# Multi-head graph attention with edge features, followed by node normalisation

A Trainium2 kernel in raw Bass, and a series of changes to it. Each change is traced through the code, then its result is given.

The tensor engine builds key/value and query tables for all nodes. Groups of 512 edges then pass through a software pipeline: gpsimd gathers `kv` rows by source node into a ring of 16 slots, and the scalar engine builds `pick_t`, which picks each edge's query row from a window of 80 nodes by matmul. The vector engine multiplies queries, edge features and keys, sums and clips the scores and weighs the values, while the scalar engine takes exponentials. Segment sums go through PSUM into `acc_t`, and finished nodes are divided, normalised and stored, partly while edges still stream. Ordering between engines comes from explicit semaphores, and a general branch handles edge lists that do not fit the window.

## The inputs

The reference program's inputs, by name, type and shape:

~~~text
x: float32 [6250, 96]
src: int32 [100000]
dst: int32 [100000]
edge_attr_96: float32 [100000, 96]
L0_gnn_Wq: float32 [96, 96]
L0_gnn_bq: float32 [96]
L0_gnn_Wk: float32 [96, 96]
L0_gnn_bk: float32 [96]
L0_gnn_We: float32 [96, 96]
L0_gnn_be: float32 [96]
L0_gnn_Wv: float32 [96, 96]
L0_gnn_bv: float32 [96]
~~~

## The kernel

This version passes the check below. Parts that the changes do not touch are left out, as marked.

~~~python
import math
from contextlib import ExitStack
import numpy as np
import concourse.bass as bass
from concourse import mybir
F32 = mybir.dt.float32
BF16 = mybir.dt.bfloat16
I32 = mybir.dt.int32
U32 = mybir.dt.uint32
ALU = mybir.AluOpType
ACT = mybir.ActivationFunctionType
AX_X = mybir.AxisListType.X
P = 128
N_NODES, N_EDGES = 6250, 100000
HEADS, HEAD_DIM = 8, 12
DIM = HEADS * HEAD_DIM
SUMS = DIM + HEADS
EPS_Z, EPS_NORM, CLIP = 1e-6, 1e-5, 5.0
GROUP_TILES = 4
GROUP = GROUP_TILES * P
GROUPS = -(-N_EDGES // GROUP)
TILES = -(-N_EDGES // P)
EDGES_PADDED = GROUPS * GROUP
PAIRS = GROUPS // 2
QUAD = 4
QUADS = GROUPS // QUAD
WINDOW = 80
EARLY = 9
GROUPS_IN_FLIGHT = 2
NODE_TILES = -(-N_NODES // P)
TABLE_TILES = NODE_TILES + 1
TABLE_ROWS = TABLE_TILES * P
STAGE = 10
STAGES = TABLE_TILES // STAGE
RING_TILES, UNITS_IN_RING = 20, 4
UNIT_FIRST = [*(t + u for t in range(0, TABLE_TILES, 10) for u in (0, 6)), TABLE_TILES]
UNITS = len(UNIT_FIRST) - 1
KVQ = 3 * DIM
X_PARTS = 10
X_PARTS_FROM, X_PARTS_EVERY = 16, 4
SPAN = 512
SPANS = -(-(N_NODES + 1) // SPAN)
ACC_NODES = SPANS * SPAN
FINAL_TILES = 4
STEP_NODES = FINAL_TILES * P
LAST_TILES = 3
FIRST_TILES = [*range(0, NODE_TILES - LAST_TILES, FINAL_TILES), NODE_TILES - LAST_TILES, NODE_TILES]
STEPS = len(FIRST_TILES) - 1
FINAL_RING = 3
KV_RING, EA_RING, REL_RING, QWIN_RING, PICK_RING, MSG_RING = 16, 8, 8, 8, 4, 4
QE_RING = 3
EARLY_UNPACED = 13
PRODUCTS_AHEAD, PACED_BY_PRODUCTS = 4, 13 * GROUP_TILES
LEAD_FIRST, LEAD_LEAST, LEAD_FALLS_EVERY, LEAD_IMPLIES_SLOT = 13, 4, 8, 12
GENERAL, WINDOWED, STREAMED = 0, 1, 2
IN_RANGE = "the least of node numbers below N_NODES, and of N_NODES where edges are padded"
FINISHED_AFTER = [math.ceil(N_EDGES / GROUP * math.sqrt(first * P / N_NODES) + 0.4) for first in FIRST_TILES[1:STEPS]]
TURNED, WEIGHED, SUMMED, ADDED = 2, 3, 5, 5
LAG_TRANSPOSE, LAG_DIVIDE, LAG_RSTD, LAG_SHIFT, LAG_NORMALISE = 7, 7, 8, 9, 10
STREAMED_STEPS = sum(after + LAG_NORMALISE < GROUPS + ADDED for after in FINISHED_AFTER)
def tiles_of(group):
    return min(GROUP_TILES, TILES - group * GROUP_TILES)
def lead(group):
    return max(LEAD_LEAST, LEAD_FIRST - max(0, group - KV_RING) // LEAD_FALLS_EVERY)
def edges_in(tile):
    return min(P, N_EDGES - tile * P)
def steps_at(group, lag, streamed):
    return [s for s in range(STREAMED_STEPS) if FINISHED_AFTER[s] + lag == group] if streamed else []
def node_bank(step, streamed):
    return (FINISHED_AFTER[step] if streamed and step < STREAMED_STEPS else step) % 2
def in_drain(step, streamed):
    return streamed and step >= STREAMED_STEPS - 1
def steps_left(streamed):
    return range(STREAMED_STEPS if streamed else 0, STEPS)
def tiles_in(step):
    return FIRST_TILES[step + 1] - FIRST_TILES[step]
def stores_of(step):
    first, n = FIRST_TILES[step], tiles_in(step)
    whole = min(n, N_NODES // P - first)
    return [(0, whole, P)] * (whole > 0) + [(whole, 1, N_NODES % P)] * (whole < n)
def stores_before(step):
    return sum(len(stores_of(s)) for s in range(step % FINAL_RING, step, FINAL_RING))
def build(nc, xT, x_rows, src_cols, dst_cols, dst_rows, eaT, weights, biases, ones, out):
# ... lines 84 to 97 left out
    kv_table = nc.dram_tensor("kv_table", [TABLE_ROWS, 2 * DIM], F32).ap()
    q_table = nc.dram_tensor("q_table", [TABLE_ROWS, DIM], F32).ap()
    rel_rows_dram = nc.dram_tensor("rel_rows_dram", [GROUPS, GROUP], BF16).ap()
    base_dram = nc.dram_tensor("base_dram", [GROUPS], F32).ap()
    span_dram = nc.dram_tensor("span_dram", [GROUPS], F32).ap()
    with ExitStack() as ctx:
        def sb(name, shape, dt):
            return ctx.enter_context(nc.sbuf_tensor(name, shape, dt))
        def two_banks(name):
            return ctx.enter_context(nc.psum_tensor(name, [P, 2, 512], F32))
        def sem(name):
            return ctx.enter_context(nc.semaphore(name))
# ... lines 110 to 205 left out
        t_copy = sem("t_copy")
        d_table = [sem(f"d_table{i}") for i in range(UNITS_IN_RING)]
        x_tr = sem("x_tr")
        x_copy = sem("x_copy")
        x_mm = sem("x_mm")
        x_kv = sem("x_kv")
        r_chain = sem("r_chain")
        r_store = sem("r_store")
        r_rel = sem("r_rel")
        r_load = sem("r_load")
        r_cols = sem("r_cols")
        r_ready = sem("r_ready")
        e_kv = [sem(f"e_kv{i}") for i in range(GROUPS_IN_FLIGHT)]
        e_ea = [sem(f"e_ea{i}") for i in range(EA_RING)]
        e_rel = [sem(f"e_rel{i}") for i in range(REL_RING)]
        e_qwin = [sem(f"e_qwin{i}") for i in range(QWIN_RING)]
        e_dist = sem("e_dist")
        e_pt = sem("e_pt")
        e_e = sem("e_e")
        e_q = sem("e_q")
        e_kq = sem("e_kq")
        e_copy = sem("e_copy")
        e_qe = sem("e_qe")
        e_turn = sem("e_turn")
        e_sum = sem("e_sum")
# ... lines 231 to 248 left out
        f_tr = sem("f_tr")
        f_z = sem("f_z")
        f_div = sem("f_div")
        f_hx = sem("f_hx")
        f_stats = sem("f_stats")
        f_moments = sem("f_moments")
        f_log = sem("f_log")
        f_rstd = sem("f_rstd")
        f_shift = sem("f_shift")
        f_y = sem("f_y")
        f_y_last = sem("f_y_last")
        f_out = [sem(f"f_out{i}") for i in range(FINAL_RING)]
        def landing_of(group):
            return e_kv[group % GROUPS_IN_FLIGHT]
        def landed(group):
            tiles = sum(tiles_of(g) for g in range(group % GROUPS_IN_FLIGHT, group + 1, GROUPS_IN_FLIGHT))
            return e_kv[group % GROUPS_IN_FLIGHT], 16 * tiles
        def node_sums(step, streamed):
            bank = ps_eq[step - (STREAMED_STEPS - 1)] if in_drain(step, streamed) else ps_seg[node_bank(step, streamed)]
            return bank[:, WINDOW:WINDOW + FINAL_TILES * SUMS]
        early_cols = EARLY * GROUP_TILES
        kv_store = kv_table.rearrange("(t p) d -> p t d", p=P)
        q_store = q_table.rearrange("(t p) d -> p t d", p=P)
        def path_of(eng):
            eng.wait_ge(r_ready, 1)
            return eng.value_load(path_i[0:1, 0:1], min_val=GENERAL, max_val=STREAMED)
        def bases_of(engine, quad):
            return nc.values_load_multi_w_load_instructions(
                base_i[0:1, quad * QUAD:(quad + 1) * QUAD], engines=[engine], min_val=0, max_val=N_NODES,
                skip_runtime_bounds_check_because=IN_RANGE)[1]
        def all_tables_stored(eng):
            for i in range(UNITS_IN_RING):
                eng.wait_ge(d_table[i], 32 * len(range(i, UNITS, UNITS_IN_RING)))
        def by_path(eng, path, windowed, general):
            with eng.If(path == STREAMED):
                windowed(True)
            with eng.Else():
                with eng.If(path == WINDOWED):
                    windowed(False)
                with eng.Else():
                    general()
        block = ctx.enter_context(nc.Block())
        @block.sync
        def _(sp):
            sp.dma_start(src_idx[:, 0:early_cols], src_cols[:, 0:early_cols]).then_inc(l_src_early, 16)
            sp.dma_start(w_all[0:DIM, :], weights).then_inc(l_w, 16)
            for i in range(STAGES):
                cols = slice(i * STAGE * P, (i + 1) * STAGE * P)
                sp.dma_start(x_t[0:DIM, cols], xT[:, cols]).then_inc(l_x[i], 16)
                if i == 0:
                    sp.wait_ge(c_zero_w, 1)
                    sp.dma_start(w_all[DIM:DIM + 1, :], biases).then_inc(l_w, 16)
                    sp.dma_start(src_idx[:, early_cols:], src_cols[:, early_cols:]).then_inc(l_src, 16)
            sp.wait_ge(r_chain, 6)
            sp.dma_start(base_dram.rearrange("(n j) -> n j", j=2), row_min[:]).then_inc(r_store, 16)
# ... lines 304 to 318 left out
            def load_features(group):
                slot = group % EA_RING
                sp.dma_start(ea[0:DIM, slot, :], eaT[:, group * GROUP:(group + 1) * GROUP]).then_inc(e_ea[slot], 16)
            def load_rows(group):
                slot = group % REL_RING
                sp.dma_start(rel_bc[:, slot, :], rel_groups[group:group + 1, :].to_broadcast([WINDOW, GROUP])
                             ).then_inc(e_rel[slot], 16)
            def load_window(group, base):
                sp.dma_start(q_win[0:WINDOW, group % QWIN_RING, :], q_table[bass.ds(base, WINDOW), :]
                             ).then_inc(e_qwin[group % QWIN_RING], 16)
# ... lines 329 to 333 left out
            def store_result(step):
                slot = step % FINAL_RING
                if step < STEPS - 1:
                    sp.wait_ge(f_y, step + 1)
                else:
                    sp.wait_ge(f_y_last, tiles_in(step))
                for tile, n, rows in stores_of(step):
                    first = (FIRST_TILES[step] + tile) * P
                    sp.dma_start(out[first:first + (n - 1) * P + rows, :].rearrange("(t p) d -> p t d", p=rows),
                                 y[0:rows, slot, tile:tile + n, :]).then_inc(f_out[slot], 16)
            def all_stored():
                for slot in range(FINAL_RING):
                    sp.wait_ge(f_out[slot], 16 * sum(len(stores_of(s)) for s in range(slot, STEPS, FINAL_RING)))
            def windowed(streamed):
                all_tables_stored(sp)
                stored = 0
                sp.wait_ge(c_zero, 3)
                for quad in range(QUADS):
                    for group, base in enumerate(bases_of(mybir.EngineType.SP, quad), quad * QUAD):
                        if group >= EA_RING:
                            sp.wait_ge(e_dist, group - REL_RING + 1)
                            load_rows(group)
                            sp.wait_ge(e_q, group - EA_RING + 1)
                            load_features(group)
                        load_window(group, base)
                    while (streamed and stored < STREAMED_STEPS
                           and FINISHED_AFTER[stored] + LAG_NORMALISE < QUAD * (quad - 2)):
                        store_result(stored)
                        stored += 1
                for step in range(stored, STEPS):
                    store_result(step)
                all_stored()
            def general():
                for slot in range(EA_RING):
                    sp.wait_ge(e_ea[slot], 16)
                    sp.wait_ge(e_rel[slot], 16)
                with sp.Fori(0, GROUPS) as group:
                    sp.wait_ge(g_free, group + 1)
                    sp.dma_start(ea[0:DIM, 0, 0:GROUP], eaT[:, bass.ds(group * GROUP, GROUP)]).then_inc(g_ea, 16)
                for step in range(STEPS):
                    store_result(step)
                all_stored()
            with sp.If(path == GENERAL):
                general()
            with sp.Else():
                with sp.If(path == WINDOWED):
                    windowed(False)
                with sp.Else():
                    windowed(True)
        @block.gpsimd
        def _(pool):
            nc.gpsimd.memset(ident[:], 0.0).then_inc(c_id0, 1)
            pool.wait_ge(c_id0, 1)
            nc.gpsimd.affine_select(out=ident[:], in_=ident[:], compare_op=ALU.not_equal, fill=1.0, base=0,
                                    pattern=[[-1, P]], channel_multiplier=1).then_inc(c_ident, 1)
            nc.gpsimd.iota(iota_i[:], pattern=[[1, SPAN]], base=0, channel_multiplier=0).then_inc(c_iota, 1)
            nc.gpsimd.iota(part_i[:], pattern=[[1, 1]], base=0, channel_multiplier=1).then_inc(c_iota, 1)
            def gather(rows, table, group, t, semaphore):
                tile = group * GROUP_TILES + t
                n = edges_in(tile)
                pool.indirect_dma_start(rows[0:n, :], None, table,
                                        bass.IndirectOffsetOnAxis(ap=src_idx[0:n, tile:tile + 1], axis=0)
                                        ).then_inc(semaphore, 16)
            def room_for(group):
                if group >= GROUPS_IN_FLIGHT:
                    pool.wait_ge(*landed(group - GROUPS_IN_FLIGHT))
            def gather_early(groups):
                for group in groups:
                    room_for(group)
                    for t in range(GROUP_TILES):
                        made = min((group * GROUP_TILES + t) * 5 // 4 - EARLY_UNPACED, TABLE_TILES // 2)
                        if made > 0:
                            pool.wait_ge(t_mm, made)
                        gather(kv[:, group, t, 0:DIM], x_rows, group, t, landing_of(group))
            def keep_pace(group, t):
                round_ = group - lead(group)
                if group * GROUP_TILES + t < PACED_BY_PRODUCTS:
                    pool.wait_ge(x_mm, min(2 * EARLY, PRODUCTS_AHEAD + (group - EARLY) * GROUP_TILES + t))
                if t == 1 and round_ >= ADDED:
                    pool.wait_ge(e_acc, round_ - ADDED + 1)
                if t == 2 and round_ + 1 >= 0:
                    pool.wait_ge(e_qe, round_ + 2)
                if t == 3 and round_ + 1 >= TURNED:
                    pool.wait_ge(e_kq, round_ + 1 - TURNED + 1)
            pool.wait_ge(l_src_early, 16)
            gather_early(range(EARLY - 1))
            path = path_of(pool)
            gather_early(range(EARLY - 1, EARLY))
            pool.wait_ge(l_src, 16)
            def windowed(streamed):
                all_tables_stored(pool)
                for group in range(EARLY, GROUPS):
                    slot = group % KV_RING
                    if group >= KV_RING and lead(group - 1) >= LEAD_IMPLIES_SLOT:
                        pool.wait_ge(e_msg, group - KV_RING + 1)
                    room_for(group)
                    for t in range(tiles_of(group)):
                        keep_pace(group, t)
                        gather(kv[:, slot, t, :], kv_table, group, t, landing_of(group))
            def general():
                all_tables_stored(pool)
                pool.wait_ge(l_dst, 16)
                pool.wait_ge(x_kv, 2 * EARLY)
                with pool.Fori(0, GROUPS) as group:
                    pool.wait_ge(g_free, group + 1)
                    cols = bass.ds(group * GROUP_TILES, GROUP_TILES)
                    nc.gpsimd.tensor_copy(g_src[:], src_idx[:, cols]).then_inc(g_idx, 1)
                    nc.gpsimd.tensor_copy(g_dst[:], dst_idx[:, cols]).then_inc(g_idx, 1)
                    pool.wait_ge(g_idx, group * 2 + 2)
                    pool.sem_inc(g_step, 1)
                    for t in range(GROUP_TILES):
                        pool.indirect_dma_start(
                            kv[:, 0, t, :], None, kv_table,
                            bass.IndirectOffsetOnAxis(ap=g_src[:, t:t + 1], axis=0)).then_inc(g_gather, 16)
                        pool.indirect_dma_start(
                            g_q[:, t, :], None, q_table,
                            bass.IndirectOffsetOnAxis(ap=g_dst[:, t:t + 1], axis=0)).then_inc(g_gather, 16)
            by_path(pool, path, windowed, general)
        @block.scalar
        def _(act):
            act.dma_start(rows_i[:], dst_rows).then_inc(l_rows, 16)
            act.dma_start(x_t[DIM:DIM + 1, :], ones[0:1, :]).then_inc(c_xones, 16)
            act.dma_start(dst_idx[:], dst_cols).then_inc(l_dst, 16)
            act.dma_start(early_t[DIM:DIM + 1, :, :], ones[0:1, 0:2 * GROUP]).then_inc(c_ones, 16)
            nc.scalar.preload_act_table_set("natural_log_exp_and_others")
            for pair in range(TABLE_TILES // 2):
                tile = 2 * pair
                if tile in UNIT_FIRST[UNITS_IN_RING:]:
                    u = UNIT_FIRST.index(tile) - UNITS_IN_RING
                    act.wait_ge(d_table[u % UNITS_IN_RING], 32 * (u // UNITS_IN_RING + 1))
                act.wait_ge(t_mm, pair + 1)
                nc.scalar.copy(node_stage[:, tile % RING_TILES:tile % RING_TILES + 2, :], ps_table[pair % 4][:, :, 0:KVQ]
                               ).then_inc(t_copy, 1)
            def early_kv(group):
                for half in range(2):
                    act.wait_ge(x_mm, 2 * group + half + 1)
                    nc.scalar.copy(kv[:, group, 2 * half:2 * half + 2, :],
                                   ps_early_kv[(2 * group + half) % 4][:, 0:4 * DIM].rearrange(
                                       "p (t d) -> p t d", t=2)).then_inc(x_kv, 1)
            act.wait_ge(c_zero, 3)
            act.dma_start(ea[DIM:DIM + 1, :, :], ones[0:1, 0:EA_RING * GROUP]).then_inc(c_ones_ea, 16)
            for group in range(EARLY):
                early_kv(group)
            act.wait_ge(c_float, 2)
            path = path_of(act)
            def load_x_by_node(part):
                tiles = slice(part * TABLE_TILES // X_PARTS, (part + 1) * TABLE_TILES // X_PARTS)
                act.dma_start(x_n[:, tiles, :], x_rows.rearrange("(t p) d -> p t d", p=P)[:, tiles, :]
                              ).then_inc(l_xn, 16)
            def make_pick_t(group):
                n = tiles_of(group) * P
                slot, b = group % REL_RING, group % 2
                act.wait_ge(e_rel[slot], 16 * (group // REL_RING + 1))
                nc.scalar.activation(distance[:, b, 0:n], rel_bc[:, slot, 0:n], ACT.Abs,
                                     bias=neg_part[0:WINDOW, :]).then_inc(e_dist, 1)
                act.wait_ge(e_dist, group + 1)
                nc.scalar.activation(pick_t[0:WINDOW, group % 3, 0:n], distance[:, b, 0:n], ACT.Relu,
                                     bias=1.0, scale=-1.0).then_inc(e_pt, 1)
            def copy_features(group):
                n = tiles_of(group) * P
                act.wait_ge(e_e, group + 1)
                nc.scalar.copy(e_t[:, group % 2, 0:n], ps_eq[2 * group % 3][0:DIM, 0:n]).then_inc(e_copy, 1)
            def exponentials(group):
                n = tiles_of(group)
                act.wait_ge(e_clip, group + 1)
                nc.scalar.activation(weight[:, 0:n, :], clipped[:, group % 2, 0:n, :], ACT.Exp).then_inc(e_weight, 1)
                nc.scalar.activation(msg[:, group % MSG_RING, 0:n, DIM:SUMS], clipped[:, group % 2, 0:n, :], ACT.Exp
                                     ).then_inc(e_exp, 1)
            def deviations(step):
                s, n = step % FINAL_RING, tiles_in(step)
                act.wait_ge(f_moments, FIRST_TILES[step + 1])
                nc.scalar.activation(log_var[:, s, 0:n], moments[:, s, 0:n, 1], ACT.Ln, bias=eps_norm[:]
                                     ).then_inc(f_log, 1)
                act.wait_ge(f_log, step + 1)
                nc.scalar.activation(rstd[:, s, 0:n], log_var[:, s, 0:n], ACT.Exp, scale=-0.5).then_inc(f_rstd, 1)
            def normalise(step):
                s, n = step % FINAL_RING, tiles_in(step)
                act.wait_ge(f_shift, step + 1)
                if step >= FINAL_RING:
                    act.wait_ge(f_out[s], 16 * stores_before(step))
                for t in range(n):
                    last = nc.scalar.activation(y[:, s, t, :], h[:, s, t, :], ACT.Identity,
                                                bias=shift[:, s, t:t + 1], scale=rstd[:, s, t:t + 1])
                last.then_inc(f_y, 1)
            def finish_nodes(steps):
                for step in steps:
                    deviations(step)
                    if step < STEPS - 1:
                        normalise(step)
            def windowed(streamed):
                make_pick_t(0)
                for group in range(TURNED + 1):
                    make_pick_t(group + 1)
                    copy_features(group)
                for group in range(GROUPS + ADDED - TURNED):
                    if group + TURNED + 2 < GROUPS:
                        make_pick_t(group + TURNED + 2)
                    if group + TURNED + 1 < GROUPS:
                        copy_features(group + TURNED + 1)
                    if group < GROUPS:
                        exponentials(group)
                    part, between = divmod(group - X_PARTS_FROM, X_PARTS_EVERY)
                    if 0 <= part < X_PARTS and between == 0:
                        load_x_by_node(part)
                    for step in steps_at(group + TURNED, LAG_RSTD, streamed):
                        deviations(step)
                    for step in steps_at(group + TURNED, LAG_NORMALISE, streamed):
                        normalise(step)
                finish_nodes(steps_left(streamed))
            def general():
                for part in range(X_PARTS):
                    load_x_by_node(part)
                with act.Fori(0, GROUPS) as group:
                    act.wait_ge(g_clip, group + 1)
                    nc.scalar.activation(msg[:, 0, :, DIM:SUMS], clipped[:, 0], ACT.Exp).then_inc(g_exp, 1)
                finish_nodes(range(STEPS))
            by_path(act, path, windowed, general)
        @block.vector
        def _(dve):
# ... lines 553 to 557 left out
            dve.wait_ge(r_chain, 1)
            nc.vector.tensor_reduce(row_min[:], rows_f, axis=AX_X, op=ALU.min).then_inc(r_chain, 1)
            nc.vector.tensor_reduce(row_max[:], rows_f, axis=AX_X, op=ALU.max).then_inc(r_chain, 1)
            dve.wait_ge(r_chain, 3)
# ... lines 562 to 577 left out
            nc.vector.tensor_copy(base_i[:], base_all[0:1, :]).then_inc(r_cols, 1)
            nc.vector.tensor_reduce(span_max[:], span_row[:], axis=AX_X, op=ALU.max).then_inc(r_cols, 1)
            for step in range(STREAMED_STEPS):
                nc.vector.tensor_reduce(least_after[:, step:step + 1], base_all[0:1, FINISHED_AFTER[step] + 1:GROUPS],
                                        axis=AX_X, op=ALU.min).then_inc(r_cols, 1)
            dve.wait_ge(r_cols, 4 + STREAMED_STEPS)
            nc.vector.tensor_scalar(fits[:], span_max[:], float(WINDOW), None, ALU.is_lt).then_inc(r_cols, 1)
            nc.vector.tensor_scalar(step_end[:], iota[0:1, 1:1 + STREAMED_STEPS], float(STEP_NODES),
                                    float((NODE_TILES - LAST_TILES) * P), ALU.mult, ALU.min).then_inc(r_cols, 1)
            dve.wait_ge(r_cols, 6 + STREAMED_STEPS)
            nc.vector.tensor_tensor(room[:], least_after[:], step_end[:], ALU.subtract).then_inc(r_cols, 1)
            dve.wait_ge(r_cols, 7 + STREAMED_STEPS)
            nc.vector.tensor_reduce(room_min[:], room[:], axis=AX_X, op=ALU.min).then_inc(r_cols, 1)
            dve.wait_ge(r_cols, 8 + STREAMED_STEPS)
            nc.vector.tensor_scalar(streams[:], room_min[:], 0.0, 1.0, ALU.is_ge, ALU.add).then_inc(r_cols, 1)
# ... lines 593 to 601 left out
            def early_copy(group):
                dve.wait_ge(x_tr, group + 1)
                if group >= 2:
                    dve.wait_ge(x_mm, 2 * (group - 2) + 2)
                nc.vector.tensor_copy(early_t[0:DIM, group % 2, :], ps_early_t[group % 2][0:DIM, :]
                                      ).then_inc(x_copy, 1)
            for group in range(EARLY):
                early_copy(group)
            dve.wait_ge(x_copy, EARLY)
            nc.vector.tensor_copy(window_iota, iota[:, 0:WINDOW]).then_inc(c_window, 1)
            dve.wait_ge(c_acc, 1)
            dve.wait_ge(c_window, 1)
            path = path_of(dve)
            def make_pick(group):
                n = tiles_of(group)
                if group >= ADDED - WEIGHED + 1:
                    dve.wait_ge(e_acc, group - (ADDED - WEIGHED))
                dve.wait_ge(e_weight, group + 1)
                rel = rel_f[:, group * GROUP_TILES:group * GROUP_TILES + n]
                nc.vector.tensor_tensor(pick[:, group % PICK_RING, 0:n, :],
                                        window_iota.unsqueeze(1).to_broadcast([P, n, WINDOW]),
                                        rel.unsqueeze(2).to_broadcast([P, n, WINDOW]), ALU.is_equal)
            def queries_times_features(group):
                n = tiles_of(group) * P
                dve.wait_ge(e_copy, group + 1)
                dve.wait_ge(e_q, group + 1)
                nc.vector.tensor_tensor(qe_t[:, group % QE_RING, 0:n], e_t[:, group % 2, 0:n],
                                        ps_eq[(2 * group + 1) % 3][0:DIM, 0:n], ALU.mult).then_inc(e_qe, 1)
            def times_keys(group):
                n, slot = tiles_of(group), group % KV_RING
                dve.wait_ge(*landed(group))
                if group < EARLY:
                    dve.wait_ge(x_kv, 2 * group + 2)
                dve.wait_ge(e_turn, group + 1)
                nc.vector.tensor_tensor(kq[:, group % 2, 0:n, :], kv[:, slot, 0:n, 0:DIM],
                                        ps_qe[group % 2][:, 0:n * DIM].rearrange("p (t d) -> p t d", t=n),
                                        ALU.mult).then_inc(e_kq, 1)
            def sum_heads(group):
                n = tiles_of(group)
                dve.wait_ge(e_kq, group + 1)
                nc.vector.tensor_reduce(score[:, group % 2, 0:n, :],
                                        kq[:, group % 2, 0:n, :].rearrange("p t (h d) -> p t h d", h=HEADS),
                                        axis=AX_X, op=ALU.add).then_inc(e_sum, 1)
            def clip(group):
                n = tiles_of(group)
                dve.wait_ge(e_sum, group + 1)
                nc.vector.tensor_scalar(clipped[:, group % 2, 0:n, :], score[:, group % 2, 0:n, :],
                                        CLIP, -CLIP, ALU.min, ALU.max).then_inc(e_clip, 1)
            def weigh_v(group):
                n = tiles_of(group)
# ... lines 652 to 659 left out
            def accumulate(group):
                if group % QUAD == 0:
                    bases.update(enumerate(bases_of(mybir.EngineType.DVE, group // QUAD), group))
                if group >= GROUPS - (ADDED - WEIGHED):
                    dve.wait_ge(e_acc, group)
                dve.wait_ge(e_seg, group + 1)
                window = acc_t[:, bass.ds(bases[group], WINDOW)]
                nc.vector.tensor_tensor(window, window, ps_seg[group % 2][0:SUMS, 0:WINDOW], ALU.add
                                        ).then_inc(e_acc, 1)
            def heads(a):
                return a.rearrange("p t (h d) -> p t h d", h=HEADS)
            def divisors(step, streamed):
                n, s = tiles_in(step), step % FINAL_RING
                dve.wait_ge(f_tr, step + 1)
                nc.vector.tensor_scalar(z_eps[:, s, 0:n, :], sums_in(step, streamed)[:, :, DIM:SUMS], EPS_Z, None, ALU.add
                                        ).then_inc(f_z, 1)
                dve.wait_ge(f_z, 2 * step + 1)
                nc.vector.reciprocal(z_inv[:, s, 0:n, :], z_eps[:, s, 0:n, :]).then_inc(f_z, 1)
# ... lines 678 to 696 left out
            def divide(step, streamed):
                divisors(step, streamed)
                quotients(step, streamed)
                statistics(step)
            def sums_in(step, streamed):
                n = tiles_in(step)
                return node_sums(step, streamed)[:, 0:n * SUMS].rearrange("p (t c) -> p t c", t=n)
            def shifts(step):
                n, s = tiles_in(step), step % FINAL_RING
                dve.wait_ge(f_rstd, step + 1)
                nc.vector.scalar_tensor_tensor(shift[:, s, 0:n], moments[:, s, 0:n, 0], -1.0, rstd[:, s, 0:n],
                                               ALU.mult, ALU.mult).then_inc(f_shift, 1)
# ... lines 709 to 723 left out
            def windowed(streamed):
                all_tables_stored(dve)
                for group in range(GROUPS + 1 if streamed else GROUPS + ADDED):
                    if group < GROUPS:
                        queries_times_features(group)
                    if TURNED <= group < GROUPS + TURNED:
                        times_keys(group - TURNED)
                    if WEIGHED <= group < GROUPS + WEIGHED:
                        make_pick(group - WEIGHED)
                    if TURNED <= group < GROUPS + TURNED:
                        sum_heads(group - TURNED)
                    if WEIGHED <= group < GROUPS + WEIGHED:
                        weigh_v(group - WEIGHED)
                    if TURNED <= group < GROUPS + TURNED:
                        clip(group - TURNED)
                    if group >= ADDED:
                        accumulate(group - ADDED)
                    if streamed and group == FINISHED_AFTER[0]:
                        dve.wait_ge(l_xn, 16 * X_PARTS)
                    for step in steps_at(group, LAG_DIVIDE, streamed):
                        divide(step, streamed)
                    for step in steps_at(group, LAG_SHIFT, streamed):
                        shifts(step)
                if streamed:
                    drain()
                else:
                    finish_nodes(steps_left(streamed), streamed)
            def drain():
# ... lines 752 to 770 left out
                normalise_last()
            def general():
                all_tables_stored(dve)
                dve.wait_ge(x_kv, 2 * EARLY)
                dve.sem_inc(g_free, 1)
                per_group = 6 + SPANS
                with dve.Fori(0, GROUPS) as group:
                    done = [0]
                    def then(instruction):
                        done[0] += 1
                        instruction.then_inc(g_chain, 1)
                        dve.wait_ge(g_chain, group * per_group + done[0])
                    cols = bass.ds(group * GROUP_TILES, GROUP_TILES)
                    then(nc.vector.tensor_copy(g_dst_f[:], dst_f[:, cols]))
                    dve.wait_ge(g_gather, group * (32 * GROUP_TILES) + 32 * GROUP_TILES)
                    then(nc.vector.tensor_tensor(kq[:, 0], g_q[:], kv[:, 0, :, 0:DIM], ALU.mult))
                    dve.wait_ge(g_e, group + 1)
                    then(nc.vector.tensor_tensor(kq[:, 1], kq[:, 0], ps_eq[0][:, 0:GROUP_TILES * DIM].rearrange(
                        "p (t d) -> p t d", t=GROUP_TILES), ALU.mult))
                    then(nc.vector.tensor_reduce(score[:, 0], heads(kq[:, 1]), axis=AX_X, op=ALU.add))
                    then(nc.vector.tensor_scalar(clipped[:, 0], score[:, 0], CLIP, -CLIP, ALU.min, ALU.max))
                    dve.sem_inc(g_clip, 1)
                    dve.wait_ge(g_exp, group + 1)
                    m = msg[:, 0]
                    then(nc.vector.tensor_tensor(
                        heads(m[:, :, 0:DIM]), heads(kv[:, 0, :, DIM:2 * DIM]),
                        m[:, :, DIM:SUMS].unsqueeze(3).to_broadcast([P, GROUP_TILES, HEADS, HEAD_DIM]), ALU.mult))
                    for span in range(SPANS):
                        for t in range(GROUP_TILES):
                            last = nc.vector.tensor_scalar(g_pick[:, t, :], iota[:], float(span * SPAN),
                                                           g_dst_f[:, t:t + 1], ALU.add, ALU.is_equal)
                        last.then_inc(g_pk, 1)
                        dve.wait_ge(g_seg, group * SPANS + (span + 1))
                        nodes = acc_t[:, span * SPAN:(span + 1) * SPAN]
                        then(nc.vector.tensor_tensor(nodes, nodes, ps_seg[0][0:SUMS, :], ALU.add))
                    dve.sem_inc(g_free, 1)
                dve.sem_inc(g_acc, 1)
                finish_nodes(range(STEPS), False)
            by_path(dve, path, windowed, general)
        @block.tensor
        def _(pe):
            pe.wait_ge(c_xones, 16)
            pe.wait_ge(c_wq, 1)
            for tile in range(TABLE_TILES):
                pair, half = divmod(tile, 2)
                if tile % STAGE == 0:
                    pe.wait_ge(l_x[tile // STAGE], 16)
                if half == 0 and pair >= 4:
                    pe.wait_ge(t_copy, pair - 3)
                last = nc.tensor.matmul(ps_table[pair % 4][:, half, 0:KVQ], x_t[:, tile * P:(tile + 1) * P], w_kvq,
                                        start=True, stop=True)
                if half == 1:
                    last.then_inc(t_mm, 1)
            pe.wait_ge(c_ident, 1)
            def early_transpose(group):
                pe.wait_ge(*landed(group))
                if group >= 2:
                    pe.wait_ge(x_copy, group - 1)
                for t in range(GROUP_TILES):
                    last = nc.tensor.transpose(ps_early_t[group % 2][0:DIM, t * P:(t + 1) * P],
                                               kv[:, group, t, 0:DIM], ident[:])
                last.then_inc(x_tr, 1)
            def early_products(group):
                pe.wait_ge(x_copy, group + 1)
                for half in range(2):
                    if 2 * group + half >= 4:
                        pe.wait_ge(x_kv, 2 * group + half - 3)
                    for j in range(2):
                        t = 2 * half + j
                        last = nc.tensor.matmul(ps_early_kv[(2 * group + half) % 4][:, j * 2 * DIM:(j + 1) * 2 * DIM],
                                                early_t[:, group % 2, t * P:(t + 1) * P], w_kv,
                                                start=True, stop=True)
                    last.then_inc(x_mm, 1)
            pe.wait_ge(t_copy, TABLE_TILES // 2)
            for group in range(EARLY + 1):
                if group < EARLY:
                    early_transpose(group)
                if group >= 1:
                    early_products(group - 1)
            pe.wait_ge(x_kv, 2 * EARLY)
            pe.wait_ge(c_ones_ea, 16)
            path = path_of(pe)
            def features_and_queries(group):
                n = tiles_of(group) * P
                slot = group % QWIN_RING
                pe.wait_ge(e_ea[slot], 16 * (group // EA_RING + 1))
                if group >= 2:
                    pe.wait_ge(e_qe, group - 1)
                nc.tensor.matmul(ps_eq[2 * group % 3][0:DIM, 0:n], w_e,
                                 ea[:, slot, 0:n], start=True, stop=True
                                 ).then_inc(e_e, 1)
                pe.wait_ge(e_qwin[slot], 16 * (group // QWIN_RING + 1))
                if group:
                    pe.wait_ge(e_copy, group)
                else:
                    pe.wait_ge(e_pt, 1)
                nc.tensor.matmul(ps_eq[(2 * group + 1) % 3][0:DIM, 0:n], q_win[:, slot, :], pick_t[:, group % 3, 0:n],
                                 start=True, stop=True).then_inc(e_q, 1)
            def turn(group):
                if group + TURNED >= GROUPS:
                    pe.wait_ge(e_qe, group + 1)
                if group >= 2:
                    pe.wait_ge(e_kq, group - 1)
                for t in range(tiles_of(group)):
                    last = nc.tensor.transpose(ps_qe[group % 2][:, t * DIM:(t + 1) * DIM],
                                               qe_t[:, group % QE_RING, t * P:(t + 1) * P], ident[0:DIM, 0:DIM])
                last.then_inc(e_turn, 1)
            def segment_sums(group, streamed):
                n = tiles_of(group)
                pe.wait_ge(e_msg, group + 1)
                if group >= 2:
                    pe.wait_ge(e_acc, group - 1)
                for step in steps_at(group, 2 + 2, streamed):
                    if not in_drain(step, streamed):
# ... lines 885 to 889 left out
            def sums_by_node(step, streamed):
                for t in range(tiles_in(step)):
                    tile = FIRST_TILES[step] + t
                    last = nc.tensor.transpose(node_sums(step, streamed)[:, t * SUMS:(t + 1) * SUMS],
                                               acc_t[:, tile * P:(tile + 1) * P], ident[0:SUMS, 0:SUMS])
                last.then_inc(f_tr, 1)
            def sums_left(steps, streamed):
                for step in steps:
                    done = max(step - 1, steps[0])
                    if done and not streamed:
                        pe.wait_ge(f_div, done)
                    sums_by_node(step, streamed)
            def windowed(streamed):
                for group in range(GROUPS + SUMMED):
                    if group < GROUPS:
                        features_and_queries(group)
                    if TURNED <= group < GROUPS + TURNED:
                        turn(group - TURNED)
                    for step in steps_at(group, LAG_TRANSPOSE, streamed):
                        pe.wait_ge(e_acc, FINISHED_AFTER[step] + 1)
                        sums_by_node(step, streamed)
                    if group >= SUMMED:
                        segment_sums(group - SUMMED, streamed)
                pe.wait_ge(e_acc, GROUPS)
                sums_left(steps_left(streamed), streamed)
            def general():
                with pe.Fori(0, GROUPS) as group:
                    pe.wait_ge(g_ea, group * 16 + 16)
                    for t in range(GROUP_TILES):
                        last = nc.tensor.matmul(ps_eq[0][:, t * DIM:(t + 1) * DIM], ea[:, 0, t * P:(t + 1) * P],
                                                w_e, start=True, stop=True)
                    last.then_inc(g_e, 1)
                    for span in range(SPANS):
                        pe.wait_ge(g_pk, group * SPANS + (span + 1))
                        for t in range(GROUP_TILES):
                            last = nc.tensor.matmul(ps_seg[0][0:SUMS, :], msg[:, 0, t, :], g_pick[:, t, :],
                                                    start=(t == 0), stop=(t == GROUP_TILES - 1))
                        last.then_inc(g_seg, 1)
                pe.wait_ge(g_acc, 1)
                sums_left(range(STEPS), False)
            by_path(pe, path, windowed, general)
def kernel(x, src, dst, edge_attr_96, L0_gnn_Wq, L0_gnn_bq, L0_gnn_Wk, L0_gnn_bk, L0_gnn_We, L0_gnn_be,
# ... lines 932 to 955 left out
    ap = {n: nc.dram_tensor(n, a.shape, mybir.dt.from_np(a.dtype), kind="ExternalInput").ap()
          for n, a in arrays.items()}
    out = nc.dram_tensor("out", [N_NODES, DIM], F32, kind="ExternalOutput").ap()
# ... lines 959 to 963 left out
~~~

## The check

Each version is built for the chip and then run in the instruction-level simulator with its race detector on. The run must end, and the outputs must be finite and agree with the reference within bounds. A version can fail by a data race (a PSUM bank conflict among them), a semaphore race, a deadlock, NaN or inf, wrong values, a read of memory that it has not written, or a refusal by the build. The simulator fills memory that was never written with NaN and refuses most reads of bytes that still belong to an earlier tile.

## Change 1, to the kernel above

This one passes the check and is taken as given; some later changes start from it.

~~~diff
--- before.py
+++ after.py
@@ -26,7 +26,7 @@
 QUADS = GROUPS // QUAD
 WINDOW = 80
 EARLY = 9
-GROUPS_IN_FLIGHT = 2
+IN_FLIGHT = 8
 NODE_TILES = -(-N_NODES // P)
 TABLE_TILES = NODE_TILES + 1
 TABLE_ROWS = TABLE_TILES * P
@@ -51,7 +51,7 @@
 QE_RING = 3
 EARLY_UNPACED = 13
 PRODUCTS_AHEAD, PACED_BY_PRODUCTS = 4, 13 * GROUP_TILES
-LEAD_FIRST, LEAD_LEAST, LEAD_FALLS_EVERY, LEAD_IMPLIES_SLOT = 13, 4, 8, 12
+LEAD_FIRST, LEAD_LEAST, LEAD_FALLS_EVERY = 13, 4, 8
 GENERAL, WINDOWED, STREAMED = 0, 1, 2
 IN_RANGE = "the least of node numbers below N_NODES, and of N_NODES where edges are padded"
 FINISHED_AFTER = [math.ceil(N_EDGES / GROUP * math.sqrt(first * P / N_NODES) + 0.4) for first in FIRST_TILES[1:STEPS]]
@@ -215,7 +215,7 @@
         r_load = sem("r_load")
         r_cols = sem("r_cols")
         r_ready = sem("r_ready")
-        e_kv = [sem(f"e_kv{i}") for i in range(GROUPS_IN_FLIGHT)]
+        e_kv = [sem(f"e_kv{i}") for i in range(IN_FLIGHT)]
         e_ea = [sem(f"e_ea{i}") for i in range(EA_RING)]
         e_rel = [sem(f"e_rel{i}") for i in range(REL_RING)]
         e_qwin = [sem(f"e_qwin{i}") for i in range(QWIN_RING)]
@@ -258,11 +258,10 @@
         f_y = sem("f_y")
         f_y_last = sem("f_y_last")
         f_out = [sem(f"f_out{i}") for i in range(FINAL_RING)]
-        def landing_of(group):
-            return e_kv[group % GROUPS_IN_FLIGHT]
-        def landed(group):
-            tiles = sum(tiles_of(g) for g in range(group % GROUPS_IN_FLIGHT, group + 1, GROUPS_IN_FLIGHT))
-            return e_kv[group % GROUPS_IN_FLIGHT], 16 * tiles
+        def landing_of(group, t):
+            return e_kv[(group * GROUP_TILES + t) % IN_FLIGHT]
+        def landed(tile):
+            return e_kv[tile % IN_FLIGHT], 16 * (tile // IN_FLIGHT + 1)
         def node_sums(step, streamed):
             bank = ps_eq[step - (STREAMED_STEPS - 1)] if in_drain(step, streamed) else ps_seg[node_bank(step, streamed)]
             return bank[:, WINDOW:WINDOW + FINAL_TILES * SUMS]
@@ -394,17 +393,17 @@
                 pool.indirect_dma_start(rows[0:n, :], None, table,
                                         bass.IndirectOffsetOnAxis(ap=src_idx[0:n, tile:tile + 1], axis=0)
                                         ).then_inc(semaphore, 16)
-            def room_for(group):
-                if group >= GROUPS_IN_FLIGHT:
-                    pool.wait_ge(*landed(group - GROUPS_IN_FLIGHT))
+            def room_for(tile):
+                if tile >= IN_FLIGHT:
+                    pool.wait_ge(*landed(tile - IN_FLIGHT))
             def gather_early(groups):
                 for group in groups:
-                    room_for(group)
                     for t in range(GROUP_TILES):
                         made = min((group * GROUP_TILES + t) * 5 // 4 - EARLY_UNPACED, TABLE_TILES // 2)
                         if made > 0:
                             pool.wait_ge(t_mm, made)
-                        gather(kv[:, group, t, 0:DIM], x_rows, group, t, landing_of(group))
+                        room_for(group * GROUP_TILES + t)
+                        gather(kv[:, group, t, 0:DIM], x_rows, group, t, landing_of(group, t))
             def keep_pace(group, t):
                 round_ = group - lead(group)
                 if group * GROUP_TILES + t < PACED_BY_PRODUCTS:
@@ -424,12 +423,12 @@
                 all_tables_stored(pool)
                 for group in range(EARLY, GROUPS):
                     slot = group % KV_RING
-                    if group >= KV_RING and lead(group - 1) >= LEAD_IMPLIES_SLOT:
+                    if group >= KV_RING:
                         pool.wait_ge(e_msg, group - KV_RING + 1)
-                    room_for(group)
                     for t in range(tiles_of(group)):
                         keep_pace(group, t)
-                        gather(kv[:, slot, t, :], kv_table, group, t, landing_of(group))
+                        room_for(group * GROUP_TILES + t)
+                        gather(kv[:, slot, t, :], kv_table, group, t, landing_of(group, t))
             def general():
                 all_tables_stored(pool)
                 pool.wait_ge(l_dst, 16)
@@ -629,7 +628,8 @@
                                         ps_eq[(2 * group + 1) % 3][0:DIM, 0:n], ALU.mult).then_inc(e_qe, 1)
             def times_keys(group):
                 n, slot = tiles_of(group), group % KV_RING
-                dve.wait_ge(*landed(group))
+                for t in range(n):
+                    dve.wait_ge(*landed(group * GROUP_TILES + t))
                 if group < EARLY:
                     dve.wait_ge(x_kv, 2 * group + 2)
                 dve.wait_ge(e_turn, group + 1)
@@ -823,7 +823,8 @@
                     last.then_inc(t_mm, 1)
             pe.wait_ge(c_ident, 1)
             def early_transpose(group):
-                pe.wait_ge(*landed(group))
+                for t in range(GROUP_TILES):
+                    pe.wait_ge(*landed(group * GROUP_TILES + t))
                 if group >= 2:
                     pe.wait_ge(x_copy, group - 1)
                 for t in range(GROUP_TILES):
@@ -860,10 +861,9 @@
                                  ea[:, slot, 0:n], start=True, stop=True
                                  ).then_inc(e_e, 1)
                 pe.wait_ge(e_qwin[slot], 16 * (group // QWIN_RING + 1))
+                pe.wait_ge(e_pt, group + 1)
                 if group:
                     pe.wait_ge(e_copy, group)
-                else:
-                    pe.wait_ge(e_pt, 1)
                 nc.tensor.matmul(ps_eq[(2 * group + 1) % 3][0:DIM, 0:n], q_win[:, slot, :], pick_t[:, group % 3, 0:n],
                                  start=True, stop=True).then_inc(e_q, 1)
             def turn(group):
~~~

## Change 2, on top of change 1

~~~diff
--- before.py
+++ after.py
@@ -483,6 +483,8 @@
                 n = tiles_of(group) * P
                 slot, b = group % REL_RING, group % 2
                 act.wait_ge(e_rel[slot], 16 * (group // REL_RING + 1))
+                if group >= 3:
+                    act.wait_ge(e_q, group - 2)
                 nc.scalar.activation(distance[:, b, 0:n], rel_bc[:, slot, 0:n], ACT.Abs,
                                      bias=neg_part[0:WINDOW, :]).then_inc(e_dist, 1)
                 act.wait_ge(e_dist, group + 1)
@@ -628,8 +630,7 @@
                                         ps_eq[(2 * group + 1) % 3][0:DIM, 0:n], ALU.mult).then_inc(e_qe, 1)
             def times_keys(group):
                 n, slot = tiles_of(group), group % KV_RING
-                for t in range(n):
-                    dve.wait_ge(*landed(group * GROUP_TILES + t))
+                dve.wait_ge(*landed(group))
                 if group < EARLY:
                     dve.wait_ge(x_kv, 2 * group + 2)
                 dve.wait_ge(e_turn, group + 1)
~~~

The change makes `make_pick_t` wait on `e_q` from the fourth group on, and replaces the loop of waits in `times_keys` with one wait on `landed(group)`. Two things are to be checked: whether `e_q` can reach `group - 2` before `make_pick_t(group)` runs, and whether the `e_kv` count waited on in `times_keys` covers every tile of `kv` that the multiply reads.

On the scalar engine `make_pick_t(group)` follows `copy_features(group - 2)`, which has waited for `e_e` at `group - 1`. The feature matmul that raises it stands behind the query matmul of `group - 3`, and the TensorE page of the Trainium skill says that matmuls complete in program order. So `e_q` is already at `group - 2`, and the new wait holds nothing up.

`landed(tile)` takes a tile number and returns `e_kv[tile % IN_FLIGHT], 16 * (tile // IN_FLIGHT + 1)`; `times_keys` now hands it a group number. For groups 0 to 8 `dve.wait_ge(x_kv, 2 * group + 2)` still orders the read, because `early_transpose` waited for all four tiles.

Group 9 is the first at or past `EARLY`. It reads tiles 36 to 39, whose gathers raise `e_kv[4]` to `e_kv[7]` to 16 * 5 = 80. `landed(9)` is `e_kv[1]` at 32, a different semaphore. What the early groups pass on for `e_kv[4]` ends with tile 28, at 64. The `e_turn` wait covers `qe_t`, which no gather feeds. Nothing orders the multiply after the gather of tile 36 into `kv`, which is a data race.

Verdict: it fails with a data race.

Result: the version failed with a data race.

~~~text
RaceCondition: Single-core race (core 0)
READ(kv) without proper synchronization with prior op WRITE(kv) that updates e_kv4 to 80, but this READ only waited on e_kv4 >= 64. The prior op is SDMA packets on SWDGE queue 0 (qPoolDynamic) engines 0,1,2,3,4,5,6,7,8,9,10,11,12,13,14,15 (#36 on engine 0).
Prior Instruction I-4802 :  PL DMACopy out=[dt.float32@kv_set+6912:[[12288, 128], [1, 192]]] in=[dt.float32@kv_table_set:[[192, 6400], [1, 192]], dt.uint32@src_idx_set+36:[[784, 128], [1, 1]], R[Pool_last_index_4800]] queue=qPoolDynamic mode=Copy oob_is_err=True cce_op=AluOpType.bypass single_packet=False ant_dge_precooked=False  update:S[e_kv4]+=16
[cut]
~~~

## Change 3, on top of change 1

~~~diff
--- before.py
+++ after.py
@@ -25,7 +25,7 @@
 QUAD = 4
 QUADS = GROUPS // QUAD
 WINDOW = 80
-EARLY = 9
+EARLY = 8
 IN_FLIGHT = 8
 NODE_TILES = -(-N_NODES // P)
 TABLE_TILES = NODE_TILES + 1
@@ -49,9 +49,6 @@
 FINAL_RING = 3
 KV_RING, EA_RING, REL_RING, QWIN_RING, PICK_RING, MSG_RING = 16, 8, 8, 8, 4, 4
 QE_RING = 3
-EARLY_UNPACED = 13
-PRODUCTS_AHEAD, PACED_BY_PRODUCTS = 4, 13 * GROUP_TILES
-LEAD_FIRST, LEAD_LEAST, LEAD_FALLS_EVERY = 13, 4, 8
 GENERAL, WINDOWED, STREAMED = 0, 1, 2
 IN_RANGE = "the least of node numbers below N_NODES, and of N_NODES where edges are padded"
 FINISHED_AFTER = [math.ceil(N_EDGES / GROUP * math.sqrt(first * P / N_NODES) + 0.4) for first in FIRST_TILES[1:STEPS]]
@@ -60,8 +57,6 @@
 STREAMED_STEPS = sum(after + LAG_NORMALISE < GROUPS + ADDED for after in FINISHED_AFTER)
 def tiles_of(group):
     return min(GROUP_TILES, TILES - group * GROUP_TILES)
-def lead(group):
-    return max(LEAD_LEAST, LEAD_FIRST - max(0, group - KV_RING) // LEAD_FALLS_EVERY)
 def edges_in(tile):
     return min(P, N_EDGES - tile * P)
 def steps_at(group, lag, streamed):
@@ -372,13 +367,7 @@
                 for step in range(STEPS):
                     store_result(step)
                 all_stored()
-            with sp.If(path == GENERAL):
-                general()
-            with sp.Else():
-                with sp.If(path == WINDOWED):
-                    windowed(False)
-                with sp.Else():
-                    windowed(True)
+            by_path(sp, path, windowed, general)
         @block.gpsimd
         def _(pool):
             nc.gpsimd.memset(ident[:], 0.0).then_inc(c_id0, 1)
@@ -396,41 +385,23 @@
             def room_for(tile):
                 if tile >= IN_FLIGHT:
                     pool.wait_ge(*landed(tile - IN_FLIGHT))
-            def gather_early(groups):
-                for group in groups:
-                    for t in range(GROUP_TILES):
-                        made = min((group * GROUP_TILES + t) * 5 // 4 - EARLY_UNPACED, TABLE_TILES // 2)
-                        if made > 0:
-                            pool.wait_ge(t_mm, made)
-                        room_for(group * GROUP_TILES + t)
-                        gather(kv[:, group, t, 0:DIM], x_rows, group, t, landing_of(group, t))
-            def keep_pace(group, t):
-                round_ = group - lead(group)
-                if group * GROUP_TILES + t < PACED_BY_PRODUCTS:
-                    pool.wait_ge(x_mm, min(2 * EARLY, PRODUCTS_AHEAD + (group - EARLY) * GROUP_TILES + t))
-                if t == 1 and round_ >= ADDED:
-                    pool.wait_ge(e_acc, round_ - ADDED + 1)
-                if t == 2 and round_ + 1 >= 0:
-                    pool.wait_ge(e_qe, round_ + 2)
-                if t == 3 and round_ + 1 >= TURNED:
-                    pool.wait_ge(e_kq, round_ + 1 - TURNED + 1)
             pool.wait_ge(l_src_early, 16)
-            gather_early(range(EARLY - 1))
+            for group in range(EARLY):
+                for t in range(GROUP_TILES):
+                    room_for(group * GROUP_TILES + t)
+                    gather(kv[:, group, t, 0:DIM], x_rows, group, t, landing_of(group, t))
+            pool.wait_ge(l_src, 16)
+            all_tables_stored(pool)
             path = path_of(pool)
-            gather_early(range(EARLY - 1, EARLY))
-            pool.wait_ge(l_src, 16)
             def windowed(streamed):
-                all_tables_stored(pool)
                 for group in range(EARLY, GROUPS):
                     slot = group % KV_RING
                     if group >= KV_RING:
                         pool.wait_ge(e_msg, group - KV_RING + 1)
                     for t in range(tiles_of(group)):
-                        keep_pace(group, t)
                         room_for(group * GROUP_TILES + t)
                         gather(kv[:, slot, t, :], kv_table, group, t, landing_of(group, t))
             def general():
-                all_tables_stored(pool)
                 pool.wait_ge(l_dst, 16)
                 pool.wait_ge(x_kv, 2 * EARLY)
                 with pool.Fori(0, GROUPS) as group:
~~~

The change sets `EARLY` to 8, removes the pacing waits from the gathers, moves `all_tables_stored(pool)` ahead of `path_of(pool)`, and branches the sync engine through `by_path`. Two things are to be checked: whether the `e_msg` wait alone orders each gather after the last reads of its `kv` slot, and whether every `d_table` count is reachable without a later gpsimd instruction.

Groups 0 to 7 fill slots 0 to 7, and groups 8 to 15 are the first to use slots 8 to 15. From group 16 on, gpsimd waits for `e_msg` at `group - KV_RING + 1`, the messages of the slot's former group k. `times_keys(k)` runs in round k + 2, where `sum_heads(k)` waits for its `e_kq`; `weigh_v(k)` follows in round k + 3. The kernel at the top releases slots for groups 16 to 32 by this same count. The count now guards every reuse, and dropping waits can add no circle.

`all_tables_stored(pool)` asks for 96 on two `d_table` semaphores and 64 on two. Behind it on gpsimd stand `path_of(pool)`, which raises nothing, then gathers of tiles 32 upward or the general loop. In `windowed`, those later `e_kv` counts are awaited by `times_keys`, behind `all_tables_stored(dve)`. `early_transpose` asks for tiles 0 to 31 only, gathered before the wait. The general loop's `g_gather` is likewise awaited behind `all_tables_stored(dve)`. The table products wait on `c_xones`, `c_wq`, `l_x` and `t_copy`, their copies on `t_mm` and `d_table`, and the sync engine's table stores stand behind waits on `c_zero_w`, `r_chain`, `r_store` and `t_copy`, none of which gpsimd raises, so the counts are reachable. `by_path(sp, path, windowed, general)` selects the same bodies as the nested branches.

Verdict: it passes the check.

Result: the version passed the check.

## Change 4, on top of change 3

~~~diff
--- before.py
+++ after.py
@@ -454,6 +454,8 @@
                 n = tiles_of(group) * P
                 slot, b = group % REL_RING, group % 2
                 act.wait_ge(e_rel[slot], 16 * (group // REL_RING + 1))
+                if group >= 3:
+                    act.wait_ge(e_q, group - 2)
                 nc.scalar.activation(distance[:, b, 0:n], rel_bc[:, slot, 0:n], ACT.Abs,
                                      bias=neg_part[0:WINDOW, :]).then_inc(e_dist, 1)
                 act.wait_ge(e_dist, group + 1)
@@ -599,8 +601,7 @@
                                         ps_eq[(2 * group + 1) % 3][0:DIM, 0:n], ALU.mult).then_inc(e_qe, 1)
             def times_keys(group):
                 n, slot = tiles_of(group), group % KV_RING
-                for t in range(n):
-                    dve.wait_ge(*landed(group * GROUP_TILES + t))
+                dve.wait_ge(*landed(group))
                 if group < EARLY:
                     dve.wait_ge(x_kv, 2 * group + 2)
                 dve.wait_ge(e_turn, group + 1)
~~~

The change adds an `e_q` wait to `make_pick_t` from the fourth group on, and has `times_keys` wait once on `landed(group)` instead of once per tile. Two things are to be checked: whether that single `e_kv` wait orders the multiply after all gathers into `kv[:, slot, 0:n]`, and whether the `e_q` wait closes no cycle with `e_pt` and `e_copy`.

In the version it starts from, `landed(tile)` returns `e_kv[tile % IN_FLIGHT], 16 * (tile // IN_FLIGHT + 1)`. `times_keys` now passes `group` where a tile number belongs. With `EARLY` at 8, groups 0 to 7 are still ordered by `dve.wait_ge(x_kv, 2 * group + 2)`: those copies follow products of `early_transpose`, which waited for all four tiles.

Group 8 skips that wait. It reads tiles 32 to 35 in slot 8, and the gather of tile 32 lifts `e_kv[0]` to 16 * 5 = 80. `landed(8)` asks `e_kv[0]` for only 32, which tile 8 reaches. The early groups add knowledge up to tile 24, a count of 64. Tiles 33 to 35 use `e_kv[1]` to `e_kv[3]`, which the call does not name. `all_tables_stored(dve)` orders the table stores, and `e_turn` only the transpose of `qe_t`. The multiply can read `kv` while the gather is still writing.

The `e_q` wait is harmless: `copy_features(group - 2)`, earlier on the scalar engine, waited for a feature matmul that follows the query matmul of `group - 3`, and matmuls complete in program order. The unordered read of `kv` is a data race.

Verdict: it fails with a data race.

Result: the version failed with a data race.

~~~text
RaceCondition: Single-core race (core 0)
READ(kv) without proper synchronization with prior op WRITE(kv) that updates e_kv0 to 80, but this READ only waited on e_kv0 >= 64. The prior op is SDMA packets on SWDGE queue 0 (qPoolDynamic) engines 0,1,2,3,4,5,6,7,8,9,10,11,12,13,14,15 (#32 on engine 0).
Prior Instruction I-4761 :  PL DMACopy out=[dt.float32@kv_set+6144:[[12288, 128], [1, 192]]] in=[dt.float32@kv_table_set:[[192, 6400], [1, 192]], dt.uint32@src_idx_set+32:[[784, 128], [1, 1]], R[Pool_last_index_4759]] queue=qPoolDynamic mode=Copy oob_is_err=True cce_op=AluOpType.bypass single_packet=False ant_dge_precooked=False  update:S[e_kv0]+=16
[cut]
~~~
